# A change to a kernel

A Trainium2 kernel in raw Bass. Each change is traced through the code before it is run; then its result is given, and at the end why.

## The inputs

The reference program's inputs, by name, type and shape:

~~~text
x: float32 [16, 256, 256]
ctx_1024: float32 [16, 256, 256]
mask_Bx1x1xS2_ik0: int32 [16, 1, 1, 256]
L0_xattn_Wq: float32 [256, 256]
L0_xattn_bq: float32 [256]
L0_xattn_Wk: float32 [256, 256]
L0_xattn_bk: float32 [256]
L0_xattn_Wv: float32 [256, 256]
L0_xattn_bv: float32 [256]
L0_xattn_Wo: float32 [256, 256]
L0_xattn_bo: float32 [256]
L0_ffn_wg: float32 [256, 8]
L0_ffn_W: float32 [8, 256, 256]
L0_ffn_b: float32 [8, 256]
~~~

## The kernel

This version passes the check below. Parts that the changes do not touch are left out, as marked.

~~~python
from contextlib import ExitStack
import concourse.bass as bass
from concourse import mybir
P = 128
ALU = mybir.AluOpType
ACT = mybir.ActivationFunctionType
AX = mybir.AxisListType
F32 = mybir.dt.float32
BF16 = mybir.dt.bfloat16
I32 = mybir.dt.int32
U32 = mybir.dt.uint32
RING = 3
EPS = 1e-5
NEG = -1e9
FAR = 1e6
PAIRS = [(0, 0), (0, 1), (1, 0), (0, 2), (2, 0), (1, 1)]
def xattn_moe(nc, x, ctx_in, mask, wq, bq, wk, bk, wv, bv, wo, bo, wg, w_exp, b_exp, out):
    B, S, D = x.shape
    E = wg.shape[1]
    T = B * S
    CAP = T // E
    H = 16
    DEP = D // H
    KC = D // P
    TC = S // P
    HH = H // 2
    QUADS = 2 * H // 4
# ... lines 28 to 31 left out
    SCALE = float(DEP) ** -0.5
    ROW = D + 4
    MEAN, RSTD, GATE, TOK = D, D + 1, D + 2, D + 3
    GT = CAP // P
# ... lines 36 to 41 stand in the diff
    m_v = mask.rearrange("b o u (c p) -> b (o u p) c", p=P)
    out_v = out.rearrange("b (c p) d -> b p c d", p=P)
    out_rows = out.rearrange("b s d -> (b s) d")
    split_d = nc.dram_tensor("split_d", (RING, 2, 3, H * DEP, S), BF16, kind="Internal").ap()
    maskp_d = nc.dram_tensor("maskp_d", (B, 3, S), BF16, kind="Internal").ap()
    negmax_d = nc.dram_tensor("negmax_d", (RING, 6, H, S), BF16, kind="Internal").ap()
    slots_d = nc.dram_tensor("slots_d", (T, ROW), F32, kind="Internal").ap()
    with ExitStack() as es:
        def sb(name, shape, dt=F32):
            return es.enter_context(nc.sbuf_tensor(name, shape, dt))
        def sem(name):
            return es.enter_context(nc.semaphore(name))
# ... lines 54 to 60 stand in the diff
        onesm = sb("onesm", [P, P], BF16)
        expo = sb("expo", [P, TC])
        iota8 = sb("iota8", [P, TC, E])
        ones_row = sb("ones_row", [3, H * S], BF16)
        mask_i = sb("mask_i", [B, S], I32)
        mask_f = sb("mask_f", [B, S])
        mask_p = sb("mask_p", [B, 3, S], BF16)
# ... lines 68 to 72 left out
        xn = sb("xn", [P, TC, D])
        xnT = sb("xnT", [P, KC, S])
        cT = sb("cT", [P, RING, KC, S])
        qk = sb("qk", [P, 2, KC, S])
        parts = sb("parts", [P, 2, 3, KC, S], BF16)
        qs = sb("qs", [P, RING, H, S], BF16)
        ks = sb("ks", [P, RING, H, S], BF16)
        v_sb = sb("v_sb", [P, RING, TC, H, 32])
        mx = sb("mx", [P, H, TC])
        nm = sb("nm", [HH, 2, S])
        zeros = sb("zeros", [P, KC * S])
# ... lines 84 to 87 left out
        av = sb("av", [P, 2, 2, S])
        rec = sb("rec", [P, 2, TC, HH])
        an = sb("an", [P, TC, D])
        anT = sb("anT", [P, KC, S])
        xr = sb("xr", [P, RING, TC, D])
        rows = sb("rows", [P, RING, TC, ROW])
# ... lines 94 to 96 left out
        x2n = sb("x2n", [P, TC, D])
        x2T = sb("x2T", [P, KC, S])
# ... lines 99 to 103 left out
        seen = sb("seen", [P, TC + 1, E], BF16)
# ... lines 105 to 113 left out
        g_rows = sb("g_rows", [P, GR, GT, ROW])
        g_flat = g_rows[:, :, :, :].rearrange("p e g r -> p (e g r)")
        w_in = g_flat[:, 0:E * KC * D].rearrange("p (e c h) -> p e c h", e=E, c=KC)
        far = g_flat[:, E * KC * D:E * KC * D + FARR * ROW]
        zero_row = probs[0:3].rearrange("p s t -> p (s t)").bitcast(BF16)
        be_sb = sb("be_sb", [P, E, D])
        weT = sb("weT", [P, E, KC, D])
# ... lines 121 to 126 left out
        bank = [es.enter_context(nc.psum_tensor(f"bank{n}", [P, 512], F32)) for n in range(8)]
        P1, P2, CB, M = bank[0:2], bank[2:4], bank[4], bank[5:8]
        wqk_landed = sem("wqk_landed")
        w_landed = sem("w_landed")
        we_landed = sem("we_landed")
        far_out = sem("far_out")
        mask_landed = sem("mask_landed")
# ... lines 134 to 139 left out
        split_out = [sem(f"split_out{s}") for s in range(RING)]
# ... lines 141 to 144 left out
        scat_out = [sem(f"scat_out{s}") for s in range(RING)]
        g_landed = [sem(f"g_landed{e}") for e in range(E)]
# ... lines 147 to 154 stand in the diff
        ln1_chain = sem("ln1_chain")
        rs1_chain = sem("rs1_chain")
# ... lines 157 to 162 stand in the diff
        max_done = sem("max_done")
        nm_chain = [sem("nm_chain0"), sem("nm_chain1")]
        p2_ready = sem("p2_ready")
        exp_done = sem("exp_done")
        pv_done = sem("pv_done")
        av_ready = [sem("av_ready0"), sem("av_ready1")]
# ... lines 169 to 172 left out
        rs2_chain = sem("rs2_chain")
        x2n_ready = sem("x2n_ready")
        route = sem("route")
# ... lines 176 to 181 stand in the diff
        gT_made = sem("gT_made")
        gT_ready = sem("gT_ready")
# ... lines 184 to 186 left out
        ROUTE1, ROUTE2 = 11, 6
        ROUTE = ROUTE1 + ROUTE2
# ... lines 189 to 199 stand in the diff
            return True if known is None else 0 <= known + stage < B
        def wait(eng, s, value):
            if isinstance(value, int) and value <= 0:
                return
            eng.wait_ge(s, value)
        def apart(eng):
            eng.sem_inc(passed, 1)
        def claim(pe, task, i, known):
            order = [t for t in TASKS if BANK[t] == BANK[task]]
            n = order.index(task)
            back = 0
            while True:
                n -= 1
                if n < 0:
                    n, back = len(order) - 1, back + 1
                if known is not None and known - back < -3:
                    return
                t = order[n]
                if known is None and back and STAGE[t] < 0:
                    return
                if has(STAGE[t], i, None if known is None else known - back):
                    wait(pe, took[t], i - back + STAGE[t] + 1)
                    return
        def slot_of(slot, stage):
            return (slot + stage) % RING
# ... lines 225 to 235 left out
        def _(sp):
# ... lines 237 to 255 left out
            def turn(i, known, slot, rnd):
# ... lines 257 to 284 left out
                if has(2, i, known):
# ... lines 286 to 290 left out
                    for side, stack in ((0, qs), (1, ks)):
                        src = split_d[s, side].rearrange("r (h d) t -> r d h t", d=DEP)
                        for n, pair in enumerate(PAIRS):
                            sp.dma_start(stack[n * DEP:(n + 1) * DEP, s], src[pair[side]]).then_inc(stack_landed[s], 16)
                    sp.dma_start(qs[MROW:MROW + 3, s].rearrange("r h t -> r (h t)"), ones_row[:, :]).then_inc(stack_landed[s], 16)
# ... lines 296 to 299 left out
                if has(-1, i, known):
                    s = slot_of(slot, -1)
                    wait(sp, took["O"], i)
                    apart(sp)
                    sp.dma_start(out_v[i - 1], rows[:, s, :, 0:D]).then_inc(store_out[s], 16)
            looped(sp, turn)
            for s in range(RING):
                n = len(range(s, B, RING))
                sp.wait_ge(scat_out[s], 32 * (n + 1))
            slots_v = slots_d.rearrange("(e g p) c -> e p g c", e=E, p=P)
            for e in range(E):
                if e >= GR:
                    sp.wait_ge(y_chain, 4 * (e - GR + 1))
                sp.dma_start(g_rows[:, e % GR], slots_v[e]).then_inc(g_landed[e], 16)
            for s in range(2):
                sp.wait_ge(y_out[s], 16 * GT * (E // 2))
        @block.gpsimd
        def _(pool):
# ... lines 318 to 320 left out
            g.memset(far, FAR).then_inc(pool_const, 1)
            g.memset(expo[:, :], -0.5).then_inc(pool_const, 1)
            g.memset(ident[:, :], 0.0).then_inc(pool_const, 1)
            g.memset(tri[:, :], 1.0).then_inc(pool_const, 1)
            pool.wait_ge(pool_const, 4)
            g.affine_select(out=ident[:, :], in_=ident[:, :], compare_op=ALU.not_equal, fill=1.0,
                            base=0, pattern=[[-1, P]], channel_multiplier=1).then_inc(pool_const, 1)
            g.affine_select(out=tri[:, :], in_=tri[:, :], compare_op=ALU.is_gt, fill=0.0,
                            base=0, pattern=[[1, P]], channel_multiplier=-1).then_inc(pool_const, 1)
            g.iota(iota8[:, :, :], pattern=[[0, TC], [1, E]], base=0, channel_multiplier=0,
                   allow_small_or_imprecise_dtypes=True).then_inc(pool_const, 1)
            g.iota(tokf[:, :], pattern=[[P, TC]], base=-S, channel_multiplier=1,
                   allow_small_or_imprecise_dtypes=True).then_inc(pool_const, 1)
            def negmax_parts(half, b):
                c = nm_chain[half]
                pool.wait_ge(took["MTb" if half else "MTa"], b + 1)
                apart(pool)
                g.tensor_tensor(nmp[:, half, 1], nm[:, half], zeros[0:HH, 0:S], ALU.add).then_inc(c, 1)
# ... lines 339 to 354 stand in the diff
                    g.tensor_scalar(rs1[:, 0], mv1[:, :, 1], EPS, None, ALU.add).then_inc(rs1_chain, 1)
# ... lines 356 to 361 stand in the diff
                    s = slot_of(slot, -1)
                    pool.wait_ge(xr_landed[s], 16 * rnd(-1))
                    apart(pool)
# ... lines 365 to 371 stand in the diff
                    g.tensor_scalar(rs2[:, :], mv2[:, :, 1], EPS, None, ALU.add).then_inc(rs2_chain, 1)
                    pool.wait_ge(rs2_chain, 3 * (i - 1) + 1)
# ... lines 374 to 382 stand in the diff
                    pool.wait_ge(rows_ready, i)
                    apart(pool)
                    for t in range(TC):
                        g.indirect_dma_start(slots_d, bass.IndirectOffsetOnAxis(ap=sloti[:, s, t:t + 1], axis=0),
# ... lines 387 to 393 stand in the diff
            looped(pool, turn)
            for s in range(RING):
                pool.wait_ge(store_out[s], 16 * (len(range(s, B, RING)) + 1))
            for e in range(E):
# ... lines 398 to 404 left out
        def _(act):
            a = nc.scalar
# ... lines 407 to 424 stand in the diff
                wait(act, nm_out[half], 16 * b)
                a.activation(nmp[:, half, 0], bank_of(task)[0:HH, 0:S], ACT.Copy, scale=-1.0).then_inc(nm_high[half], 1)
            def sums_evac(half, b, quads):
                act.wait_ge(pv_done, quads)
                wait(act, made["C1T"], b + half)
# ... lines 430 to 448 stand in the diff
                    act.wait_ge(p2_ready, H * i + (n + 1))
                    wait(act, pv_done, QUADS * i + (n // 2 - 1))
                    a.activation(probs[:, n % 4], P2[n % 2][:, :], ACT.Exp,
                                 bias=mbias[:, slot, (n // 2) % 2:(n // 2) % 2 + 1], scale=SCALE).then_inc(exp_done, 1)
                for k in range(QUADS):
                    if k == 1 and has(3, i, known):
                        wait(act, made["V"], i + 1)
                        evac("CT", i + 3, cT[:, slot_of(slot, 3)].rearrange("p c t -> p (c t)"))
# ... lines 457 to 496 stand in the diff
                    act.wait_ge(gT_made, 2 * e + r + 1)
                    if e >= 2:
                        act.wait_ge(y_made, 2 * (e - 2) + r + 1)
                    a.activation(g_T[:, e % 2, r].rearrange("p c t -> p (c t)"), P1[r][:, :], ACT.Copy).then_inc(gT_ready, 1)
# ... lines 501 to 524 stand in the diff
                v.reciprocal(rec[:, half], src[:, :, :, DEP]).then_inc(rec_done[half], 1)
                dve.wait_ge(rec_done[half], b + 1)
                if half == 0:
                    wait(dve, made["NT"], b)
                v.tensor_tensor(an[:, :, half * P:(half + 1) * P].rearrange("p q (h d) -> p q h d", d=DEP),
# ... lines 530 to 544 stand in the diff
                v.scalar_tensor_tensor(out=nm[:, half], in0=bank_of(task)[0:HH, 0:S], scalar=-1.0,
                                       in1=nmp[:, half, 0], op0=ALU.mult, op1=ALU.subtract).then_inc(took[task], 1)
# ... lines 547 to 553 left out
            def turn(i, known, slot, rnd):
                sp1 = slot_of(slot, -1)
                def maximum(h):
                    dve.wait_ge(p1_ready, H * (i + 1) + (h + 1))
                    if h == 0:
                        wait(dve, made["MTa"], i + 1)
                    if h == HH:
                        wait(dve, made["MTb"], i + 1)
                    v.tensor_reduce(mx[:, h], P1[h % 2][:, :].rearrange("p (q t) -> p q t", q=TC),
                                    AX.X, ALU.max).then_inc(max_done, 1)
                def gate_and_place():
                    b = i - 1
                    n = [0]
                    def step(ins):
                        n[0] += 1
                        ins.then_inc(route, 1)
                    def steps_done():
                        dve.wait_ge(route, ROUTE * b + n[0])
                    dve.wait_ge(made["R"], i)
                    v.tensor_copy(lg[:, :, :], bank_of("R")[:, 0:TC * E].rearrange("p (q e) -> p q e", e=E)
                                  ).then_inc(took["R"], 1)
                    dve.wait_ge(took["R"], i)
                    apart(dve)
                    for t in range(TC):
                        step(v.max(top[:, t], lg[:, t]))
                    step(v.tensor_copy(seen[:, 0], seen[:, TC]))
                    steps_done()
                    apart(dve)
                    for t in range(TC):
                        step(v.max_index(topi[:, t], top[:, t], lg[:, t]))
                    step(v.tensor_tensor(ld[:, :, :], lg[:, :, :], top[:, :, 0:1].to_broadcast([P, TC, E]), ALU.subtract))
                    steps_done()
                    step(v.tensor_copy(expf[:, :], topi[:, :, 0]))
                    steps_done()
                    step(v.tensor_tensor(oh[:, :, :], iota8[:, :, :],
                                         expf[:, :].rearrange("p (q o) -> p q o", o=1).to_broadcast([P, TC, E]), ALU.is_equal))
                    for t in range(TC):
                        steps_done()
                        step(v.tensor_tensor(seen[:, t + 1], seen[:, t], oh[:, t], ALU.add))
                    step(v.tensor_scalar(tokf[:, :], tokf[:, :], float(S), None, ALU.add))
                    assert n[0] == ROUTE1
                def finish_rows():
# ... lines 596 to 605 left out
                    v.tensor_tensor(loc[:, :, :], bank_of("L")[:, 0:TC * E].rearrange("p (q e) -> p q e", e=E),
                                    oh[:, :, :], ALU.mult).then_inc(took["L"], 1)
# ... lines 608 to 619 left out
                    v.tensor_copy(sloti[:, sp1], slotf[:, :]).then_inc(rows_ready, 1)
                    assert n[0] == ROUTE
                for k in range(QUADS):
                    if has(1, i, known):
                        maximum(2 * k)
                    if k == 0 and has(3, i, known):
                        dve.wait_ge(x_landed[slot_of(slot, 3)], 16 * rnd(3))
                        statistics(x_sb[:, slot_of(slot, 3)], st1, mv1, ln1_chain, i + 3)
                    if k == 1 and has(3, i, known):
                        dve.wait_ge(rs1_chain, 2 * (i + 4))
                        wait(dve, made["XT"], i + 3)
                        for t in range(TC):
# ... lines 632 to 640 stand in the diff
                        dve.wait_ge(scat_out[sp1], 32 * rnd(-1))
                        v.tensor_tensor(rows[:, sp1, :, 0:D], bank_of("O")[:, :].rearrange("p (q n) -> p q n", q=TC),
# ... lines 643 to 664 stand in the diff
                        wait(dve, exp_done, H * i)
# ... lines 666 to 685 stand in the diff
                dve.wait_ge(g_landed[e], 16)
                if e >= 2:
                    dve.wait_ge(gT_made, 2 * (e - 1))
                for t in range(GT):
# ... lines 690 to 698 stand in the diff
                for r in range(2):
                    dve.wait_ge(y_made, 2 * e + r + 1)
                    if 2 * e + r:
                        dve.wait_ge(y_chain, 4 * e + 2 * r)
                    v.tensor_tensor(g_y[:, :, :], g_bank(e, r)[:, :].rearrange("p (q n) -> p q n", q=2),
                                    be_sb[:, e].rearrange("p (o n) -> p o n", o=1).to_broadcast([P, 2, D]),
                                    ALU.add).then_inc(y_chain, 1)
                    dve.wait_ge(y_chain, 4 * e + 2 * r + 1)
                    for q in range(2):
                        t = 2 * r + q
                        o = v.scalar_tensor_tensor(out=g_out[:, e % 2, t], in0=g_y[:, q], scalar=g_rows[:, e % GR, t, GATE:GATE + 1],
                                                   in1=g_rows[:, e % GR, t, 0:D], op0=ALU.mult, op1=ALU.add)
                    o.then_inc(y_chain, 1)
        @block.tensor
# ... lines 713 to 719 stand in the diff
                    for t in range(2):
                        r = t_.transpose(o[:, c * S + t * P:c * S + (t + 1) * P], src(c, t), ident[:, :])
                r.then_inc(made[task], 1)
            def product(task, lhs, rhs):
                o = bank_of(task)
                for n in range(2):
                    for c in range(2):
                        r = t_.matmul(o[:, n * S:(n + 1) * S], lhs(c, n), rhs(c, n), start=(c == 0), stop=(c == 1))
                r.then_inc(made[task], 1)
            def times_v(i, known, k, slot):
                g, c = k // 2, k % 2
                pe.wait_ge(exp_done, H * i + (2 * k + 2))
                if k == 0:
                    pe.wait_ge(took["V"], i + 1)
                    wait(pe, av_ready[1], i)
                if k == QUADS // 2:
                    pe.wait_ge(av_ready[0], i + 1)
                for j in range(4):
                    n = 2 * k + j // 2
                    r = t_.matmul(CB[32 * j:32 * j + 32, (g % 2) * S:(g % 2 + 1) * S], v_sb[:, slot, c, 4 * g + j, :],
                                  probs[:, n % 4, (j % 2) * S:(j % 2 + 1) * S], start=(c == 0), stop=(c == 1))
                r.then_inc(pv_done, 1)
            def negmax(task, half, b, i, known):
                pe.wait_ge(max_done, H * b + HH * (half + 1))
                claim(pe, task, i, known)
                for q in range(TC):
# ... lines 746 to 755 stand in the diff
                    if n == 0:
                        pe.wait_ge(nm_landed[0][slot], 16 * rnd(0))
                    if n == QUADS:
                        pe.wait_ge(nm_landed[1][slot], 16 * rnd(0))
                    wait(pe, exp_done, H * i + (n - 1))
# ... lines 761 to 765 left out
                def logits_by_query(h):
                    s = slot_of(slot, 1)
                    if h == 0:
                        pe.wait_ge(stack_landed[s], 16 * STACK_DMAS * rnd(1))
                    wait(pe, max_done, H * (i + 1) + (h - 1))
# ... lines 771 to 775 left out
                for k in range(QUADS):
# ... lines 777 to 780 left out
                    if k == 0 and has(0, i, known):
                        negmax("MTb", 1, i, i, known)
                    if k == 1 and has(-1, i, known):
# ... lines 784 to 799 stand in the diff
                    if has(0, i, known):
                        logits_by_key(2 * k + 1)
                    if has(1, i, known):
                        logits_by_query(2 * k + 1)
                    if k > 0 and has(0, i, known):
                        times_v(i, known, k - 1, slot)
                    if k == 0 and has(-1, i, known):
                        times_v(i - 1, known, QUADS - 1, slot_of(slot, -1))
                    if k == 0 and has(3, i, known):
                        pe.wait_ge(c_landed[s3], 16 * rnd(3))
                        claim(pe, "CT", i, known)
                        transposes("CT", lambda cc, t: c_sb[:, s3, t, cc * P:(cc + 1) * P])
                    if k == 1 and has(3, i, known):
# ... lines 813 to 842 stand in the diff
                        o = bank_of("L")[:, 0:TC * E]
# ... lines 844 to 858 stand in the diff
                for r in range(2):
                    if e >= 1:
# ... lines 861 to 867 left out
            pe.wait_ge(weT_ready, E)
# ... lines 869 to 899 left out
~~~

## The check

Each version is built for the chip and then run in the instruction-level simulator with its race detector on. The run must end, and the outputs must be finite and agree with the reference within bounds. A version can fail by a data race, a semaphore race, a deadlock, NaN or inf, wrong values, a read of memory that it has not written, or a refusal by the build. The simulator fills memory that was never written with NaN and refuses most reads of bytes that still belong to an earlier tile. The race detector takes semaphore waits and drains, with what follows from them, as order. Queue order serves between TensorE's matmuls and transposes, except in the row-tile case below; on another engine it does not order a compute instruction's write after an earlier compute instruction's read, whatever the distance. It also counts as data races, when nothing orders them, two engines on one PSUM bank and 32-partition quadrant, reads included; two matmuls from different row tiles of one tiling mode into one bank and quadrant; and two Pool instructions in which different Q7 cores both read or both write the same 16 partitions, the cores being counted from each operand's start partition. A wait on an engine's compute instruction covers its earlier compute instructions. Most reads of SBUF or PSUM bytes last written under another tensor's name are refused, padding included.

## Change 1, to the kernel above

~~~diff
--- before.py
+++ after.py
@@ -36,6 +36,7 @@
     FARR = 4
     FARS = T // (FARR * P)
     GR = 6
+    assert E == QUADS
     assert S == 256 and D == 256 and KC == 2 and TC == 2 and KROWS <= P
     x_v = x.rearrange("b (c p) d -> b p c d", p=P)
     c_v = ctx_in.rearrange("b (c p) d -> b p c d", p=P)
@@ -54,7 +55,8 @@
         w_sb = {n: sb(f"w{n}", [P, KC, D]) for n in "qkvo"}
         wg_sb = sb("wg_sb", [P, KC, E])
         bias_qk = sb("bias_qk", [P, 2, KC])
-        bv_sb = sb("bv_sb", [P, D])
+        bv_sb = sb("bv_sb", [P, KC])
+        bv_wide = sb("bv_wide", [P, KC, P])
         bo_sb = sb("bo_sb", [P, D])
         ident = sb("ident", [P, P])
         tri = sb("tri", [P, P], BF16)
@@ -147,8 +149,8 @@
         y_out = [sem(f"y_out{s}") for s in range(2)]
         pool_const = sem("pool_const")
         dve_const = sem("dve_const")
-        BANK = {"MTb": 0, "CT": 2, "C2T": 1, "K": 0, "XT": 2, "NT": 1, "O": 1, "MTa": 0, "Q": 2, "C1T": 0,
-                "X2T": 1, "R": 1, "V": 2, "L": 1}
+        BANK = {"MTb": 0, "CT": 2, "C2T": 1, "K": 0, "NT": 1, "XT": 2, "O": 1, "MTa": 0, "Q": 2, "X2T": 1,
+                "C1T": 0, "R": 1, "V": 2, "L": 1}
         TASKS = list(BANK)
         made = {t: sem(f"made_{t}") for t in TASKS}
         took = {t: sem(f"took_{t}") for t in TASKS}
@@ -157,6 +159,7 @@
         xn_ready = sem("xn_ready")
         high_done = {t: sem(f"high_done_{t}") for t in "QK"}
         mid_done = {t: sem(f"mid_done_{t}") for t in "QK"}
+        rest_done = {t: sem(f"rest_done_{t}") for t in "QK"}
         split_done = sem("split_done")
         nm_high = [sem("nm_high0"), sem("nm_high1")]
         p1_ready = sem("p1_ready")
@@ -176,6 +179,7 @@
         le_ready = sem("le_ready")
         rows_ready = sem("rows_ready")
         passed = sem("passed")
+        bias_ready = sem("bias_ready")
         we_T = sem("we_T")
         weT_ready = sem("weT_ready")
         gn_ready = sem("gn_ready")
@@ -189,11 +193,12 @@
         STACK_DMAS = 2 * len(PAIRS) + 2
         STAGE = {"XT": 3, "CT": 3, "K": 3, "Q": 3, "V": 1, "MTa": 1, "MTb": 0, "C1T": 0,
                  "C2T": -1, "NT": -1, "O": -1, "X2T": -1, "R": -1, "L": -1}
-        WTURN = {-3: range(0, E // 2), -2: range(E // 2, E)}
         FULL = range(1, B - 3)
         assert len(FULL) % RING == 0
         def g_bank(e, r):
             return ((P2[0], P2[1]), (CB, M[0]))[e % 2][r]
+        def we_bank(e):
+            return (P1[0], P1[1], P2[0], P2[1])[e % 4]
         def bank_of(task):
             return M[BANK[task]]
         def has(stage, i, known):
@@ -339,16 +344,17 @@
                 pool.wait_ge(c, 2 * b + 1)
                 apart(pool)
                 g.tensor_tensor(nmp[:, half, 2], nm[:, half], nmp[:, half, 1], ALU.subtract).then_inc(c, 1)
+            def rest_part(task, b):
+                side = 1 if task == "K" else 0
+                pool.wait_ge(high_done[task], b + 1)
+                apart(pool)
+                g.tensor_tensor(qk[:, side], qk[:, side], parts[:, side, 0], ALU.subtract).then_inc(rest_done[task], 1)
             def low_part(task, b):
                 side = 1 if task == "K" else 0
                 pool.wait_ge(mid_done[task], b + 1)
                 apart(pool)
                 g.tensor_tensor(parts[:, side, 2], qk[:, side], parts[:, side, 1], ALU.subtract).then_inc(split_done, 1)
             def turn(i, known, slot, rnd):
-                if known == -1:
-                    far_v = slots_d.rearrange("(n p r) c -> n p (r c)", p=P, r=FARR)
-                    for n in range(FARS):
-                        g.dma_start(far_v[n], far).then_inc(scat_out[n // 2] if n < 2 * RING else far_out, 16)
                 if has(3, i, known):
                     pool.wait_ge(ln1_chain, 4 * (i + 4))
                     apart(pool)
@@ -356,6 +362,11 @@
                     pool.wait_ge(rs1_chain, 2 * (i + 3) + 1)
                     apart(pool)
                     g.tensor_tensor(rs1[:, 1], rs1[:, 0], expo[:, :], ALU.pow).then_inc(rs1_chain, 1)
+                if known in (-3, -2):
+                    far_v = slots_d.rearrange("(n p r) c -> n p (r c)", p=P, r=FARR)
+                    half = FARS // 2 * (known + 3)
+                    for n in range(half, half + FARS // 2):
+                        g.dma_start(far_v[n], far).then_inc(scat_out[n // 2] if n < 2 * RING else far_out, 16)
                 if has(0, i, known):
                     negmax_parts(1, i)
                 if has(-1, i, known):
@@ -365,7 +376,7 @@
                     g.tensor_tensor(xr[:, s], xr[:, s], bo_sb[:, :].rearrange("p (o n) -> p o n", o=1).to_broadcast([P, TC, D]),
                                     ALU.add).then_inc(xr_ready, 1)
                 if has(3, i, known):
-                    low_part("K", i + 3)
+                    rest_part("K", i + 3)
                 if has(-1, i, known):
                     pool.wait_ge(ln2_chain, 4 * i)
                     apart(pool)
@@ -374,9 +385,12 @@
                     apart(pool)
                     g.tensor_tensor(rows[:, s, :, RSTD], rs2[:, :], expo[:, :], ALU.pow).then_inc(rs2_chain, 1)
                     g.tensor_copy(rows[:, s, :, MEAN], mv2[:, :, 0]).then_inc(rs2_chain, 1)
+                if has(3, i, known):
+                    low_part("K", i + 3)
                 if has(1, i, known):
                     negmax_parts(0, i + 1)
                 if has(3, i, known):
+                    rest_part("Q", i + 3)
                     low_part("Q", i + 3)
                 if has(-1, i, known):
                     s = slot_of(slot, -1)
@@ -387,7 +401,7 @@
                                              rows[:, s, t, :], None, bounds_check=T - 1, oob_is_err=False
                                              ).then_inc(scat_out[s], 16)
                 if known == 0:
-                    pool.wait_ge(w_landed, 16 * 5)
+                    pool.wait_ge(bias_ready, 3)
                     pool.wait_ge(far_out, 16 * (FARS - 2 * RING))
                     for n in range(RING):
                         pool.wait_ge(scat_out[n], 32)
@@ -407,18 +421,23 @@
             def evac(task, b, dst):
                 act.wait_ge(made[task], b + 1)
                 a.activation(dst, bank_of(task)[:, :], ACT.Copy).then_inc(took[task], 1)
+            def projected(task, b):
+                side = 1 if task == "K" else 0
+                act.wait_ge(made[task], b + 1)
+                wait(act, split_done, 2 * b)
+                for c in range(KC):
+                    r = a.activation(qk[:, side, c], bank_of(task)[:, c * S:(c + 1) * S], ACT.Identity,
+                                     bias=bias_qk[:, side, c:c + 1])
+                r.then_inc(took[task], 1)
             def high_part(task, b, prev_out):
                 side = 1 if task == "K" else 0
-                act.wait_ge(made[task], b + 1)
+                act.wait_ge(took[task], b + 1)
                 if prev_out is not None:
                     wait(act, *prev_out)
-                for c in range(KC):
-                    r = a.activation(parts[:, side, 0, c], bank_of(task)[:, c * S:(c + 1) * S], ACT.Identity,
-                                     bias=bias_qk[:, side, c:c + 1])
-                r.then_inc(high_done[task], 1)
+                a.activation(parts[:, side, 0], qk[:, side], ACT.Copy).then_inc(high_done[task], 1)
             def mid_part(task, b):
                 side = 1 if task == "K" else 0
-                act.wait_ge(took[task], b + 1)
+                act.wait_ge(rest_done[task], b + 1)
                 a.activation(parts[:, side, 1], qk[:, side], ACT.Copy).then_inc(mid_done[task], 1)
             def neg_evac(task, half, b):
                 act.wait_ge(made[task], b + 1)
@@ -430,19 +449,19 @@
                 a.activation(av[:, half], CB[:, :].rearrange("p (g t) -> p g t", g=2), ACT.Copy).then_inc(av_ready[half], 1)
             def weights(e):
                 act.wait_ge(we_T, e + 1)
-                a.activation(weT[:, e].rearrange("p c f -> p (c f)"), CB[:, :] if e % 2 else P2[0][:, :], ACT.Copy).then_inc(weT_ready, 1)
+                a.activation(weT[:, e].rearrange("p c f -> p (c f)"), we_bank(e)[:, :], ACT.Copy).then_inc(weT_ready, 1)
             for n, w in (("k", wk), ("q", wq)):
                 act.dma_start(w_sb[n][:, :, :], w.rearrange("(c p) n -> p c n", p=P)).then_inc(wqk_landed, 16)
             for n, v in enumerate((bq, bk)):
                 act.dma_start(bias_qk[:, n, :], v.rearrange("(c p) -> p c", p=P),
                               allow_slow_non_contiguous=True).then_inc(wqk_landed, 16)
             act.dma_start(mask_i[:, :], mask.rearrange("b o u s -> (b o u) s")).then_inc(mask_landed, 16)
-            act.dma_start(w_in[:, :, :, :], w_exp.rearrange("e (c p) h -> p e c h", p=P)).then_inc(we_landed, 16)
             for n, w in (("v", wv), ("o", wo)):
                 act.dma_start(w_sb[n][:, :, :], w.rearrange("(c p) n -> p c n", p=P)).then_inc(w_landed, 16)
             act.dma_start(wg_sb[:, :, :], wg.rearrange("(c p) e -> p c e", p=P)).then_inc(w_landed, 16)
-            for t, v in ((bv_sb, bv), (bo_sb, bo)):
-                act.dma_start(t[:, :], v.rearrange("(o n) -> o n", o=1).to_broadcast([P, D])).then_inc(w_landed, 16)
+            act.dma_start(bv_sb[:, :], bv.rearrange("(c p) -> p c", p=P), allow_slow_non_contiguous=True).then_inc(w_landed, 16)
+            act.dma_start(bo_sb[:, :], bo.rearrange("(o n) -> o n", o=1).to_broadcast([P, D])).then_inc(w_landed, 16)
+            act.dma_start(w_in[:, :, :, :], w_exp.rearrange("e (c p) h -> p e c h", p=P)).then_inc(we_landed, 16)
             act.dma_start(be_sb[:, :, :], b_exp.rearrange("(o e) d -> o e d", o=1).to_broadcast([P, E, D])).then_inc(we_landed, 16)
             def turn(i, known, slot, rnd):
                 def probabilities(n):
@@ -457,40 +476,50 @@
                     if k == 2 and has(3, i, known):
                         if known is not None:
                             act.wait_ge(wqk_landed, 16 * 4)
-                        prev = (split_out[slot_of(slot, 2)], 16 * rnd(2)) if known is None or known + 2 >= 0 else None
-                        high_part("K", i + 3, prev)
-                    if k == 3 and has(-1, i, known):
-                        evac("NT", i - 1, anT[:, :, :].rearrange("p c t -> p (c t)"))
+                        projected("K", i + 3)
+                    if k == 3 and has(3, i, known):
+                        evac("XT", i + 3, xnT[:, :, :].rearrange("p c t -> p (c t)"))
                     if k == 5 and has(3, i, known):
-                        high_part("Q", i + 3, None)
-                    if k == 6 and has(-1, i, known):
-                        evac("X2T", i - 1, x2T[:, :, :].rearrange("p c t -> p (c t)"))
+                        projected("Q", i + 3)
                     if has(0, i, known):
                         if k == 0:
                             act.wait_ge(mbias_ready, i + 1)
                         probabilities(2 * k)
                     if k == 0 and has(0, i, known):
                         neg_evac("MTb", 1, i)
-                    if k == 2 and has(3, i, known):
-                        evac("XT", i + 3, xnT[:, :, :].rearrange("p c t -> p (c t)"))
+                    if k == 2 and has(-1, i, known):
+                        evac("NT", i - 1, anT[:, :, :].rearrange("p c t -> p (c t)"))
                     if k == 4 and has(1, i, known):
                         neg_evac("MTa", 0, i + 1)
+                    if k == 5 and has(-1, i, known):
+                        evac("X2T", i - 1, x2T[:, :, :].rearrange("p c t -> p (c t)"))
+                    if k == 7 and has(1, i, known):
+                        s = slot_of(slot, 1)
+                        wait(act, pv_done, QUADS * i)
+                        act.wait_ge(made["V"], i + 2)
+                        a.activation(v_sb[:, s, :, :, 0:DEP],
+                                     bank_of("V")[:, :].rearrange("p (c h d) -> p c h d", c=TC, d=DEP),
+                                     ACT.Copy).then_inc(took["V"], 1)
                     if has(0, i, known):
                         probabilities(2 * k + 1)
                     if k == 0 and has(-1, i, known):
                         sums_evac(1, i - 1, QUADS * i)
-                    if k == 3 and has(3, i, known):
-                        mid_part("K", i + 3)
+                    if k == 2 and has(3, i, known):
+                        prev = (split_out[slot_of(slot, 2)], 16 * rnd(2)) if known is None or known + 2 >= 0 else None
+                        high_part("K", i + 3, prev)
                     if k == 4 and has(0, i, known):
                         sums_evac(0, i, QUADS * i + QUADS // 2)
+                    if k == 4 and has(3, i, known):
+                        mid_part("K", i + 3)
+                    if k == 5 and has(3, i, known):
+                        high_part("Q", i + 3, None)
                     if k == 6 and has(3, i, known):
                         mid_part("Q", i + 3)
                     if k == 7 and has(-1, i, known):
                         act.wait_ge(route, ROUTE * (i - 1) + ROUTE1)
                         a.activation(le[:, :, :], ld[:, :, :], ACT.Exp).then_inc(le_ready, 1)
-                if known is not None and known in WTURN:
-                    for e in WTURN[known]:
-                        weights(e)
+                    if known == B:
+                        weights(k)
             looped(act, turn)
             for e in range(E):
                 for r in range(2):
@@ -501,24 +530,27 @@
         @block.vector
         def _(dve):
             v = nc.vector
-            v.memset(ones_row[:, :], 1.0).then_inc(dve_const, 1)
-            v.memset(zero_row, 0.0).then_inc(dve_const, 1)
-            v.memset(onesm[:, :], 1.0)
-            v.memset(zeros[:, :], 0.0)
-            v.memset(seen[:, :, :], 0.0)
-            for s in range(RING):
-                v.memset(v_sb[:, s], 1.0)
-            dve.wait_ge(mask_landed, 16)
-            v.tensor_scalar(mask_f[:, :], mask_i[:, :], NEG / SCALE, None, ALU.mult).then_inc(dve_const, 1)
-            dve.wait_ge(dve_const, 3)
-            v.tensor_copy(mask_p[:, 0], mask_f[:, :]).then_inc(dve_const, 1)
-            dve.wait_ge(dve_const, 4)
-            v.tensor_tensor(mask_f[:, :], mask_f[:, :], mask_p[:, 0], ALU.subtract).then_inc(dve_const, 1)
-            dve.wait_ge(dve_const, 5)
-            v.tensor_copy(mask_p[:, 1], mask_f[:, :]).then_inc(dve_const, 1)
-            dve.wait_ge(dve_const, 6)
-            v.tensor_tensor(mask_p[:, 2], mask_f[:, :], mask_p[:, 1], ALU.subtract).then_inc(dve_const, 1)
-            dve.wait_ge(pool_const, 8)
+            def constants():
+                v.memset(ones_row[:, :], 1.0).then_inc(dve_const, 1)
+                v.memset(zero_row, 0.0).then_inc(dve_const, 1)
+                dve.wait_ge(mask_landed, 16)
+                v.tensor_scalar(mask_f[:, :], mask_i[:, :], NEG / SCALE, None, ALU.mult).then_inc(dve_const, 1)
+                dve.wait_ge(dve_const, 3)
+                v.tensor_copy(mask_p[:, 0], mask_f[:, :]).then_inc(dve_const, 1)
+                dve.wait_ge(dve_const, 4)
+                v.tensor_tensor(mask_f[:, :], mask_f[:, :], mask_p[:, 0], ALU.subtract).then_inc(dve_const, 1)
+                dve.wait_ge(dve_const, 5)
+                v.tensor_copy(mask_p[:, 1], mask_f[:, :]).then_inc(dve_const, 1)
+                dve.wait_ge(dve_const, 6)
+                v.tensor_tensor(mask_p[:, 2], mask_f[:, :], mask_p[:, 1], ALU.subtract).then_inc(dve_const, 1)
+                v.memset(onesm[:, :], 1.0)
+                v.memset(zeros[:, :], 0.0)
+                v.memset(seen[:, :, :], 0.0)
+                for s in range(RING):
+                    v.memset(v_sb[:, s], 1.0)
+                dve.wait_ge(w_landed, 16 * 5)
+                v.tensor_copy(bv_wide[:, :, :], bv_sb[:, :].rearrange("p (c o) -> p c o", o=1).to_broadcast([P, KC, P])
+                              ).then_inc(bias_ready, 1)
             def normalise(task, half, b):
                 src = bank_of(task)[:, :].rearrange("p (q h e) -> p q h e", q=TC, e=32)
                 dve.wait_ge(made[task], b + 1)
@@ -530,15 +562,6 @@
                                 src[:, :, :, 0:DEP],
                                 rec[:, half].rearrange("p q (h o) -> p q h o", o=1).to_broadcast([P, TC, HH, DEP]),
                                 ALU.mult).then_inc(took[task], 1)
-            def rest(task, b):
-                side = 1 if task == "K" else 0
-                dve.wait_ge(high_done[task], b + 1)
-                wait(dve, split_done, 2 * b)
-                for c in range(KC):
-                    r = v.scalar_tensor_tensor(out=qk[:, side, c], in0=bank_of(task)[:, c * S:(c + 1) * S],
-                                               scalar=bias_qk[:, side, c:c + 1], in1=parts[:, side, 0, c],
-                                               op0=ALU.add, op1=ALU.subtract)
-                r.then_inc(took[task], 1)
             def neg_rest(task, half, b):
                 dve.wait_ge(nm_high[half], b + 1)
                 wait(dve, nm_chain[half], 2 * b)
@@ -632,9 +655,15 @@
                             r = v.tensor_scalar(xn[:, t], x_sb[:, slot_of(slot, 3), t], mv1[:, t, 0:1],
                                                 rs1[:, 1, t:t + 1], ALU.subtract, ALU.mult)
                         r.then_inc(xn_ready, 1)
-                    if k == 2 and has(3, i, known):
-                        rest("K", i + 3)
-                    if k == 4 and has(-1, i, known):
+                    if k == 6 and has(0, i, known):
+                        normalise("C1T", 0, i)
+                    if has(1, i, known):
+                        maximum(2 * k + 1)
+                    if k == 0 and has(0, i, known):
+                        neg_rest("MTb", 1, i)
+                    if k == 1 and has(-1, i, known):
+                        normalise("C2T", 1, i - 1)
+                    if k == 3 and has(-1, i, known):
                         dve.wait_ge(made["O"], i)
                         dve.wait_ge(xr_ready, i)
                         dve.wait_ge(store_out[sp1], 16 * rnd(-1))
@@ -643,22 +672,6 @@
                                         xr[:, sp1], ALU.add).then_inc(took["O"], 1)
                         dve.wait_ge(took["O"], i)
                         statistics(rows[:, sp1, :, 0:D], st2, mv2, ln2_chain, i - 1)
-                    if k == 5 and has(-1, i, known):
-                        dve.wait_ge(rs2_chain, 3 * i)
-                        for t in range(TC):
-                            r = v.tensor_scalar(x2n[:, t], rows[:, sp1, t, 0:D], rows[:, sp1, t, MEAN:MEAN + 1],
-                                                rows[:, sp1, t, RSTD:RSTD + 1], ALU.subtract, ALU.mult)
-                        r.then_inc(x2n_ready, 1)
-                    if k == 6 and has(0, i, known):
-                        normalise("C1T", 0, i)
-                    if k == 7 and has(-1, i, known):
-                        gate_and_place()
-                    if has(1, i, known):
-                        maximum(2 * k + 1)
-                    if k == 0 and has(0, i, known):
-                        neg_rest("MTb", 1, i)
-                    if k == 1 and has(-1, i, known):
-                        normalise("C2T", 1, i - 1)
                     if k == 3 and has(1, i, known):
                         s = slot_of(slot, 1)
                         dve.wait_ge(mc_landed[s], 16 * rnd(1))
@@ -666,20 +679,21 @@
                         v.tensor_scalar(mbias[:, s], mask_c[:, s], NEG, None, ALU.mult).then_inc(mbias_ready, 1)
                     if k == 4 and has(1, i, known):
                         neg_rest("MTa", 0, i + 1)
-                    if k == 5 and has(3, i, known):
-                        rest("Q", i + 3)
-                    if k == 7 and has(1, i, known):
-                        s = slot_of(slot, 1)
-                        dve.wait_ge(made["V"], i + 2)
-                        if known is not None:
-                            dve.wait_ge(w_landed, 16 * 5)
-                        wait(dve, pv_done, QUADS * i)
-                        v.tensor_tensor(v_sb[:, s, :, :, 0:DEP],
-                                        bank_of("V")[:, :].rearrange("p (c h d) -> p c h d", c=TC, d=DEP),
-                                        bv_sb[:, :].rearrange("p (o h d) -> p o h d", o=1, d=DEP).to_broadcast([P, TC, H, DEP]),
-                                        ALU.add).then_inc(took["V"], 1)
+                    if k == 4 and has(-1, i, known):
+                        dve.wait_ge(rs2_chain, 3 * i)
+                        for t in range(TC):
+                            r = v.tensor_scalar(x2n[:, t], rows[:, sp1, t, 0:D], rows[:, sp1, t, MEAN:MEAN + 1],
+                                                rows[:, sp1, t, RSTD:RSTD + 1], ALU.subtract, ALU.mult)
+                        r.then_inc(x2n_ready, 1)
+                    if k == 6 and has(-1, i, known):
+                        gate_and_place()
                     if k == 7 and has(-1, i, known):
                         finish_rows()
+                if known == -3:
+                    constants()
+                if known == -1:
+                    dve.wait_ge(bias_ready, 2)
+                    v.tensor_tensor(bo_sb[:, :], bo_sb[:, :], bank_of("O")[:, 0:D], ALU.add).then_inc(bias_ready, 1)
             looped(dve, turn)
             dve.wait_ge(we_landed, 32)
             def slots_normed(e):
@@ -690,9 +704,10 @@
                     v.tensor_scalar(g_n[:, e % 2, t], g_rows[:, e % GR, t, 0:D], g_rows[:, e % GR, t, MEAN:MEAN + 1],
                                     g_rows[:, e % GR, t, RSTD:RSTD + 1], ALU.subtract, ALU.mult).then_inc(gn_ready, 1)
             slots_normed(0)
+            slots_normed(1)
             for e in range(E):
-                if e + 1 < E:
-                    slots_normed(e + 1)
+                if e + 2 < E:
+                    slots_normed(e + 2)
                 if e >= 2:
                     dve.wait_ge(y_out[e % 2], 16 * GT * (e // 2))
                 v.tensor_copy(g_tok[:, e], g_rows[:, e % GR, :, TOK])
@@ -713,7 +728,6 @@
         def _(pe):
             t_ = nc.tensor
             pe.wait_ge(pool_const, 8)
-            pe.wait_ge(dve_const, 7)
             def transposes(task, src):
                 o = bank_of(task)
                 for c in range(2):
@@ -746,10 +760,13 @@
                     r = t_.transpose(bank_of(task)[0:HH, q * P:(q + 1) * P], mx[:, half * HH:(half + 1) * HH, q], ident[:, :])
                 r.then_inc(made[task], 1)
             def turn(i, known, slot, rnd):
-                if known is not None and known == -3:
+                if known == -3:
                     pe.wait_ge(wqk_landed, 16 * 4)
-                if known is not None and known == -1:
-                    pe.wait_ge(w_landed, 16 * 5)
+                if known == -1:
+                    pe.wait_ge(bias_ready, 1)
+                    for c in range(KC):
+                        r = t_.matmul(bank_of("O")[:, 0:D], bv_wide[:, c, :], w_sb["o"][:, c, :], start=(c == 0), stop=(c == KC - 1))
+                    r.then_inc(bias_ready, 1)
                     pe.wait_ge(const_out, 16 * 2 * RING)
                 def logits_by_key(n):
                     k = n // 2
@@ -784,16 +801,30 @@
                         pe.wait_ge(av_ready[1], i)
                         claim(pe, "C2T", i, known)
                         transposes("C2T", lambda q, gg: av[:, 1, gg, q * P:(q + 1) * P])
-                    if k == 2 and has(3, i, known):
-                        pe.wait_ge(xn_ready, i + 4)
-                        claim(pe, "XT", i, known)
-                        transposes("XT", lambda cc, t: xn[:, t, cc * P:(cc + 1) * P])
+                    if k == 2 and has(-1, i, known):
+                        pe.wait_ge(took["C2T"], i)
+                        claim(pe, "NT", i, known)
+                        transposes("NT", lambda cc, t: an[:, t, cc * P:(cc + 1) * P])
+                    if k == 3 and has(-1, i, known):
+                        pe.wait_ge(took["NT"], i)
+                        if known == 1:
+                            pe.wait_ge(bias_ready, 3)
+                        claim(pe, "O", i, known)
+                        product("O", lambda cc, n: anT[:, cc, n * P:(n + 1) * P], lambda cc, n: w_sb["o"][:, cc, :])
                     if k == 4 and has(1, i, known):
                         negmax("MTa", 0, i + 1, i, known)
-                    if k == 5 and has(0, i, known):
-                        pe.wait_ge(av_ready[0], i + 1)
-                        claim(pe, "C1T", i, known)
-                        transposes("C1T", lambda q, gg: av[:, 0, gg, q * P:(q + 1) * P])
+                    if k == 5 and has(-1, i, known):
+                        pe.wait_ge(x2n_ready, i)
+                        claim(pe, "X2T", i, known)
+                        transposes("X2T", lambda cc, t: x2n[:, t, cc * P:(cc + 1) * P])
+                    if k == 6 and has(-1, i, known):
+                        pe.wait_ge(took["X2T"], i)
+                        claim(pe, "R", i, known)
+                        for t in range(TC):
+                            for cc in range(KC):
+                                r = t_.matmul(bank_of("R")[:, t * E:(t + 1) * E], x2T[:, cc, t * P:(t + 1) * P], wg_sb[:, cc, :],
+                                              start=(cc == 0), stop=(cc == KC - 1))
+                        r.then_inc(made["R"], 1)
                     if k == 7 and has(1, i, known):
                         claim(pe, "V", i, known)
                         product("V", lambda cc, n: cT[:, s1, cc, n * P:(n + 1) * P], lambda cc, n: w_sb["v"][:, cc, :])
@@ -813,30 +844,18 @@
                         pe.wait_ge(took["CT"], i + 4)
                         claim(pe, "K", i, known)
                         product("K", lambda cc, n: w_sb["k"][:, cc, n * P:(n + 1) * P], lambda cc, n: cT[:, s3, cc, :])
-                    if k == 2 and has(-1, i, known):
-                        pe.wait_ge(took["C2T"], i)
-                        claim(pe, "NT", i, known)
-                        transposes("NT", lambda cc, t: an[:, t, cc * P:(cc + 1) * P])
-                    if k == 3 and has(-1, i, known):
-                        pe.wait_ge(took["NT"], i)
-                        claim(pe, "O", i, known)
-                        product("O", lambda cc, n: anT[:, cc, n * P:(n + 1) * P], lambda cc, n: w_sb["o"][:, cc, :])
+                    if k == 2 and has(3, i, known):
+                        pe.wait_ge(xn_ready, i + 4)
+                        claim(pe, "XT", i, known)
+                        transposes("XT", lambda cc, t: xn[:, t, cc * P:(cc + 1) * P])
                     if k == 4 and has(3, i, known):
                         pe.wait_ge(took["XT"], i + 4)
                         claim(pe, "Q", i, known)
                         product("Q", lambda cc, n: w_sb["q"][:, cc, n * P:(n + 1) * P], lambda cc, n: xnT[:, cc, :])
-                    if k == 5 and has(-1, i, known):
-                        pe.wait_ge(x2n_ready, i)
-                        claim(pe, "X2T", i, known)
-                        transposes("X2T", lambda cc, t: x2n[:, t, cc * P:(cc + 1) * P])
-                    if k == 6 and has(-1, i, known):
-                        pe.wait_ge(took["X2T"], i)
-                        claim(pe, "R", i, known)
-                        for t in range(TC):
-                            for cc in range(KC):
-                                r = t_.matmul(bank_of("R")[:, t * E:(t + 1) * E], x2T[:, cc, t * P:(t + 1) * P], wg_sb[:, cc, :],
-                                              start=(cc == 0), stop=(cc == KC - 1))
-                        r.then_inc(made["R"], 1)
+                    if k == 5 and has(0, i, known):
+                        pe.wait_ge(av_ready[0], i + 1)
+                        claim(pe, "C1T", i, known)
+                        transposes("C1T", lambda q, gg: av[:, 0, gg, q * P:(q + 1) * P])
                     if k == 7 and has(-1, i, known):
                         pe.wait_ge(route, ROUTE * (i - 1) + ROUTE1)
                         claim(pe, "L", i, known)
@@ -844,15 +863,15 @@
                         t_.matmul(o, tri[:, :], oh[:, :, :].rearrange("p q e -> p (q e)"), start=True, stop=False)
                         t_.matmul(o, onesm[:, :], seen[:, 0:TC, :].rearrange("p q e -> p (q e)"), start=False, stop=True
                                   ).then_inc(made["L"], 1)
-                if known is not None and known in WTURN:
-                    pe.wait_ge(we_landed, 32)
-                    for e in WTURN[known]:
-                        if e >= 2:
-                            pe.wait_ge(weT_ready, e - 1)
+                    if known == B:
+                        if k == 0:
+                            pe.wait_ge(we_landed, 32)
+                        if k >= 4:
+                            pe.wait_ge(weT_ready, k - 3)
                         for c in range(KC):
                             for f in range(KC):
-                                r = t_.transpose((CB if e % 2 else P2[0])[:, c * D + f * P:c * D + (f + 1) * P],
-                                                 w_in[:, e, f, c * P:(c + 1) * P], ident[:, :])
+                                r = t_.transpose(we_bank(k)[:, c * D + f * P:c * D + (f + 1) * P],
+                                                 w_in[:, k, f, c * P:(c + 1) * P], ident[:, :])
                         r.then_inc(we_T, 1)
             looped(pe, turn)
             def slots_T(e):
~~~

### Trace

1. Hunks in order.
- `assert E == QUADS`: 2*16//4 = 8, so E is 8.
- `bv_sb` becomes [P, KC], and `bv_wide` is new.
- `BANK` order: bank 0 is MTb, K, MTa, C1T; bank 1 is C2T, NT, O, X2T, R, L; bank 2 is CT, XT, Q, V.
- New semaphores `rest_done` and `bias_ready`. `WTURN` goes and `we_bank` comes: P1[0], P1[1], P2[0], P2[1].
- Pool: `rest_part` on `qk`, far stores split over turns -3 and -2, K and Q parts moved, wait on `bias_ready`.
- ACT: `projected` writes `qk`, `high_part` reads `qk`, the V evacuation arrives, `w_in` loads later, `weights(k)` runs in turn B.
- DVE: `constants()` after turn -3, `rest` removed, steps moved earlier, bias sum into `bo_sb` after turn -1, `slots_normed` two ahead.
- PE: bias product in bank 1, tasks reordered, expert weight transposes moved from turns -3/-2 to the end of each k of turn B.

2. Sizes. `FULL` has B-4 turns, a multiple of 3. GT = B/4 is whole, and `FARS - 2 * RING` is not negative. B = 16 fits: FARS = 8, CAP = 512, GT = 4, ROW = 260. One `g_rows` slot is 4*260 = 1040 floats per partition. Any B that fits is at least 16, so slots are never smaller.

3. Does the PE order match `BANK`? PE issues MTb, CT; C2T, K; NT, XT; O; MTa, Q; X2T, C1T; R; V, L. Bank 0 sees MTb, K, MTa, C1T; bank 1 sees C2T, NT, O, X2T, R, L; bank 2 sees CT, XT, Q, V. `claim` therefore waits on the actual predecessor in each bank, except for C2T when `known` is None, where it returns without a wait.

4. Bias fold. `constants()` waits `w_landed` 80 (v, o, wg, bv, bo), copies `bv_wide` and raises `bias_ready` to 1. PE waits 1, accumulates over two chunks in bank 1 and raises it to 2. DVE waits 2, writes `bo_sb`, raises it to 3. Each increment follows a wait on the previous one, so there is no semaphore race. The value is bv·wo + bo. With softmax weights summing to 1, dropping bv from V is equivalent.

5. Can C2T in turn 1 overwrite bank 1 while DVE still reads the bias? `claim` emits no wait there, and no PE wait for `bias_ready` 3 stands before it. But in turn 0 PE waits `max_done` at H*(i+1)+(h-1), for example 17, raised by maxima that DVE issues after the bias add. That wait covers the earlier DVE read.

6. `v_sb`: ACT writes columns 0:DEP after `made["V"]`. PE made V after `bias_ready` 1, which comes after the DVE memsets of 1.0. PE reads only after `took["V"]`. The padding column is written and ordered.

7. K/Q split. `projected` waits `split_done` 2b, so Pool has finished with the old `qk`. Then come `took`, `high_part`, `high_done`, `rest_part`, `rest_done`, `mid_part`, `mid_done`, `low_part`. Pool works in place on partitions starting at 0, with `apart` before each. The `prev` wait before the K high part also protects the Q half, since Q follows on the same ACT stream. This chain closes.

8. Could the turn hang? Pool's `rest_part("K")` needs ACT k=2. Its rs2 step needs DVE k=3, which needs O at PE k=3, which needs NT evacuated at ACT k=2. `low_part("K")` needs ACT k=4, whose `mid_part` needs only the earlier Pool rest. DVE x2n at k=4 needs the rs2 step, which does not depend on ACT k=4. R needs X2T evacuated at ACT k=5, the gate sits at DVE k=6, and L at PE k=7. No printed cycle appears. SP lines 237 to 255, which place any wait on `dve_const`, are left out, so the start order against `constants()` cannot be checked fully.

9. Far stores: turn -3 does n = 0..3, turn -2 does 4..7. Six go to `scat_out` (32 each) and two to `far_out`. Pool waits for all before the first scatter, so the counts hold.

10. PSUM for the weights in turn B. P2 was last read by exp in turn 15. PE's `times_v(i - 1, QUADS - 1)` at k=0 waits `exp_done` H*16 before the block that ends that iteration. P1 was last read by maxima, covered by `negmax("MTb")` in turn 15. From k=4 on, `weT_ready` k-3 covers bank reuse. Before the gather phase PE waits `weT_ready` E. The banks are safe.

11. `w_in` is a view of `g_flat`, that is, of `g_rows`. It used to be read in turns -3 and -2, long before `g_rows` was loaded. Now PE reads it in turn B: expert e occupies floats 512e to 512e+511. Expert 7 is at 3584..4095. Slot 3 of `g_rows` covers 3120..4159, so `sp.dma_start(g_rows[:, e % GR], slots_v[e])` with e = 3 overwrites expert 7's weights.

12. What holds that DMA back? SP waits only `sp.wait_ge(scat_out[s], 32 * (n + 1))`; `y_chain` is waited only for e >= 6. The last scatter follows `rows_ready` 16, from `finish_rows`, which needs L (`bank_of("L")`, made at PE k=7) and the `le` exponent on ACT. PE's blocks for k=0..6 are issued before L, so `made["L"]` covers experts 0..6.

13. Expert 7: in iteration k=7, `made["L"]` is raised first. After it stands `if known == B`, with a wait on `weT_ready` 4 and the four transposes reading `w_in[:, 7, f, ...]`, ending in `we_T` 8. ACT exponentiates `le` before `weights(7)`. So the chain L, DVE, Pool, scatter, SP never passes through `we_T` 8 or `weT_ready` 8. The left-out middle of `finish_rows` is untouched by the change.

14. Could DMA queue order or the distance in time serve? No. The Trainium skill's DMA page gives the completion semaphore as the ordering a kernel author has, and nothing here waits on PE's read. If B were larger, slots would be larger, and some slot among the first six loads would still cover these bytes, since `w_in` must fit in `g_rows`.

15. Weighing: numerics, banks, bias and the split chain close in the printed lines; the hidden SP start is the only other open point. The missing order between PE's expert 7 transposes and SP's load of `g_rows[:, 3]` exists on every schedule. The race detector should report a read and a DMA write on the same SBUF bytes with nothing between them. Forecast: a data race at the end of turn B.

Verdict before the run: it fails with a data race (chance of passing: 5 in 100).

### Result

The version failed with a data race.

~~~text
RaceCondition: Single-core race (core 0)
WRITE(g_rows) without proper synchronization with prior op READ(g_rows) which is PE instruction #2367, but this WRITE is only synchronized with PE instructions through #2366. The current op is SDMA packets on HWDGE queue of SP (qSPDynamicHW) engines 0,1,2,3,4,5,6,7,8,9,10,11,12,13,14,15 (#394 on engine 0).
Prior Instruction I-4978 :  PE Matmult wait:S[weT_ready]>=4 out=[dt.float32@bank3_set:[[512, 128], [1, 128]]] in=[dt.float32@ident_set:[[128, 128], [1, 128]], dt.float32@g_rows_set+3584:[[6240, 128], [1, 128]]] start_tensor_calc=True stop_tensor_calc=True is_transpose=True tile_size=(128, 128) tile_position=(0, 0) 
Current Instruction I-495 :  SP DMACopy out=[dt.float32@g_rows_set+3120:[[6240, 128], [260, 4], [1, 260]]] in=[dt.float32@slots_d_set+399360:[[260, 128], [33280, 4], [1, 260]]] queue=qSPDynamicHW mode=Copy oob_is_err=True cce_op=AluOpType.bypass single_packet=False ant_dge_precooked=True  update:S[g_landed3]+=16
~~~

## Trying a fix

Steps 11 to 13 found it. The prior PE Matmult reads `g_rows` at float 3584 after `weT_ready` 4: expert 7's transpose. The SP copy I-495, with `g_landed3`, writes from 3120. SP lacks order after this read, so it must wait for `we_T` at E before the loads.

~~~diff
--- before.py
+++ after.py
@@ -313,4 +313,5 @@
                 sp.wait_ge(scat_out[s], 32 * (n + 1))
             slots_v = slots_d.rearrange("(e g p) c -> e p g c", e=E, p=P)
+            sp.wait_ge(we_T, E)
             for e in range(E):
                 if e >= GR:
~~~

`we_T` rises once per expert, on the last transpose, and reaches 8 only after every read of `w_in`; all loads stand behind the wait. The `w_in` writes are ordered through `we_landed` too. No cycle appears: expert 7 needs `weT_ready` 4, which ACT raises without any gather load. The main risk is a fault hidden in the gather phase, where `slots_normed` now runs two ahead, but its `gT_made` and `y_chain` counts close. Chance of passing: 88 in 100.

The patched version passed the check.

The run confirms that the wait for `we_T` orders SP's loads after expert 7's reads, and that no hang or second fault shows in the simulator; the patched version was not run on a chip. This cures the fault. The one wait also stands before the loads of slots 0 to 2, whose bytes L's order already covered, so their possible overlap with expert 7's transposes is given up. The printed lines show no other place to mend.

## Why change 1 failed

The rule is the check's: semaphore waits and drains, with what follows from them, make order, and a wait on one PE instruction covers that instruction and the earlier ones, but none issued later. SP's waits reach PE through L, and expert 7's transposes are issued after L. Before the change they ran in turn -2, so the last L covered them.

On a chip the order is equally missing, but the load comes after `finish_rows` and the scatters, while `weT_ready` 4 is already met before `le_ready`. PE would probably finish first; not run.

The trace in hindsight. Steps 11 to 13 decided it and hold. The row length 6240 = 6*4*260 and the DRAM offset 399360 = 3*512*260 confirm B = 16 from step 2. Step 8 left the SP start open because those lines are left out; the patched version, which differs by one wait, shows in the simulator that neither a hang nor a bank, bias or split fault remained.

To carry over. When reads of a buffer move later in a kernel, find every tensor that shares its bytes and check that the next writer waits for the last moved read, since a wait on an earlier instruction of the same PE iteration stops short of it.
